# A change to a kernel

A Trainium2 kernel in raw Bass. Each change is traced through the code before it is run; then its result is given, and at the end why.

## The inputs

From the reference program:

~~~python
kernel_name = 'mk_adaln_d1_jaxref_r8_c929d4'
~~~

The reference program's inputs, by name, type and shape:

~~~text
L0_attn_x: float32 [16, 256, 128]
L0_attn_ln1_w: float32 [128]
L0_attn_Wq: float32 [128, 128]
L0_attn_Wk: float32 [128, 128]
L0_attn_Wv: float32 [128, 128]
L0_attn_rel_bias: float32 [32, 16]
L0_attn_scale: float32 [16]
L0_attn_Wo: float32 [128, 128]
L0_attn_ln2_w: float32 [128]
L0_attn_W1: float32 [128, 512]
L0_attn_W2: float32 [512, 128]
L0_ffn_gate_w: float32 [32, 128]
L0_ffn_w1: float32 [32, 128, 96]
L0_ffn_w3: float32 [32, 128, 96]
L0_ffn_w2: float32 [32, 96, 128]
L0_ffn_e_bias: float32 [32]
L0_c: float32 [16, 128]
L0_wmod: float32 [128, 768]
~~~

## The kernel

This version passes the check below. Parts that the changes do not touch are left out, as marked.

~~~python
from contextlib import ExitStack
import math
import numpy as np
import concourse.bass as bass
from concourse import mybir
ALU = mybir.AluOpType
ACT = mybir.ActivationFunctionType
F32 = mybir.dt.float32
BF16 = mybir.dt.bfloat16
I32 = mybir.dt.int32
U32 = mybir.dt.uint32
AX_X = mybir.AxisListType.X
RMAX = bass.bass_isa.ReduceOp.max
P = 128
NB, SEQ, D = 16, 256, 128
TPB = SEQ // P
NT = NB * TPB
H, HD = 16, 8
HID = 512
NBUCKET, MAXDIST = 32, 128
# ... lines 21 to 27 stand in the diff
UW = 2 * HW
QH = 4
DW = 144
YROWS = NT * P * TOPK
PARTS = 2
FIRST_PART = 12
NV = PARTS * NE
REGION = max(FIRST_PART, NB - FIRST_PART) * SEQ + P
DUMMY = NV * REGION
XTILES = NT * TOPK + NV
XG = 4
SLOTS = 64
LIVES = YROWS // (SLOTS * P)
YGROUP = 4
PGROUPS = FIRST_PART * TPB * TOPK // YGROUP
XSTEPS = XTILES // XG
GROUP = 4
BUFS = 8
PTILES = [FIRST_PART * TPB * TOPK + NE, (NB - FIRST_PART) * TPB * TOPK + NE]
NPAIR = NB // 2
S_A, S_B = 0, 2
PRE, CTX = 4, 6
def bucket_one_hot():
    out = np.zeros((NBUCKET, RL), np.float32)
    exact = NBUCKET // 2
    for d in range(1, SEQ):
        if d < exact:
            n = d
        else:
            big = np.log(np.float32(d) / np.float32(exact)) / np.float32(np.log(MAXDIST / exact))
            n = min(exact + int(np.float32(big * np.float32(NBUCKET - exact))), NBUCKET - 1)
        out[n, d + P - 1] = 1.0
    return out
def build(nc, x, ln1_w, Wq, Wk, Wv, rel_bias, scale, Wo, ln2_w, W1, W2, gate_w, w1, w3, w2, e_bias, c, wmod,
          onehot, out):
    ctx = ExitStack()
    with ctx:
# ... lines 65 to 85 left out
        wo = sb("wo", [P, D])
        w1s = sb("w1s", [P, HID])
        w2s = sb("w2s", [P, HID // P, D])
# ... lines 89 to 106 left out
        X = sb("X", [P, NT, D])
        YQ = sb("YQ", [P, NT * D + GROUP * TPB * TOPK * DW])
        Y = YQ[:, 0:NT * D].rearrange("p (n d) -> p n d", d=D)
        BIAS = sb("BIAS", [P, UNITS, UW])
# ... lines 111 to 113 left out
        stats = sb("stats", [P, NT, 6])
        mean = sb("mean", [P, NT])
        var = sb("var", [P, NT])
        rstd = sb("rstd", [P, NT])
        st1 = sb("st1", [P, NT])
        st2 = sb("st2", [P, NT])
# ... lines 120 to 130 left out
        hmask = sb("hmask", [P, QH])
        QKT = YQ[:, NT * D:]
        QM = [QKT[:, i * (QH + 1) * SEQ:i * (QH + 1) * SEQ + QH * SEQ].rearrange("p (j t) -> p j t", j=QH)
              for i in range(2)]
        KT = [QKT[:, i * (QH + 1) * SEQ + QH * SEQ:(i + 1) * (QH + 1) * SEQ] for i in range(2)]
# ... lines 136 to 149 left out
        yss = sb("yss", [P, NT])
# ... lines 151 to 183 left out
        place_no = sb("place_no", [P, NT * TOPK])
        group_no = sb("group_no", [P, 2 * PARTS])
        cnt = sb("cnt", [P, NE])
        pads = sb("pads", [1, NV], I32)
        over = sb("over", [P, 1])
        ends = sb("ends", [P, NE])
        endi = sb("endi", [P, 2, NE], I32)
        edge = sb("edge", [P, 2, NE])
        part = sb("part", [P, NE])
        upto = sb("upto", [P, NE])
        lead = sb("lead", [P, NE])
        tend = sb("tend", [P, NE])
        onesf = sb("onesf", [P, NE])
        ge = sb("ge", [P, NE])
        gl = sb("gl", [P, NE])
        gp = sb("gp", [P, NE])
        gt = sb("gt", [P, NE])
        tsum = sb("tsum", [P, 4])
        tpos = sb("tpos", [P, 2])
        tv = sb("tv", [P, PARTS, 4], I32)
        treg = sb("treg", [1, 7, P], I32)
        pad_row = sb("pad_row", [P, DW])
        zero = sb("zero", [P, 1])
        xg = [PR[i][:, 0:XG * DW].rearrange("p (j w) -> p j w", w=DW) for i in range(4)]
        xgT = [v_flat[1][:, i, 0:XG * P] for i in range(2)]
        sg = [L[i][:, 0:XG * INNER] for i in range(2)]
        aa = [QKN[:, 0:XG * INNER], QKR[:, 0:XG * INNER]]
        aT = [hid[1][:, 0:2, :].rearrange("p a b -> p (a b)"), YT[:, :, :].rearrange("p a b -> p (a b)")]
        yidx = sb("yidx", [P, SLOTS + YGROUP], I32)
        tag = [sb(f"tag{i}", [P, XG, 2]) for i in range(4)]
        G = [f[:, i * TPB * TOPK * D:(i + 1) * TPB * TOPK * D].rearrange("p (t k d) -> p t k d", t=TPB, k=TOPK)
             for f, n in ((w13, 6), (w2r[:, :, :].rearrange("p e d -> p (e d)"), 4)) for i in range(n)]
        acc = [v_flat[0].rearrange("p t x -> p (t x)")[:, i * SEQ:(i + 1) * SEQ].rearrange(
            "p (t d) -> p t d", t=TPB) for i in range(4)]
# ... lines 218 to 224 stand in the diff
            ys_ready yr_ready pool_y xh_ready h_scaled h_ready h_kept xt_done hT_ready qkv_done raw_done sq_done ss_ready rs_done v_ready
            qn_done qkt_done
            qkt_act qkt_dve qk_done l_ready g_max g_in g_dve exp_done pv_done yt_ready o2_done o3_done o4_done
            ynt_ready o5_done y_ready
            c_s m_t m_tev m_hid relu_act w1_scaled m_z z_done
            m_s rt_s rg_s r_t r_tev r_lg r_bk r_th r_mask r_rank ln_ready xn_ready  pos_ready
             cnt_pe zero_ready zero_done  x_rows0 x_rows1 x_rows2 x_rows3  t_ready wr_t ld_t
            xt_pe xt_ev gu_pe sg_act a_dve at_pe at_act y_pe y_ev xg_ev yz yst0 yst1 yst2 yst3 pad_ready pad_done settled
             acc_s sum_s acc_ready ost0 ost1 ost2 ost3 ks_pe scat0 scat1 scat2 scat3 scat4 scat5 scat6 scat7 h2_copies""".split()
        names += [f"g_rows{i}" for i in range(len(G))] + [f"g_free{i}" for i in range(NB - len(G))]
        s = {n: sem(n) for n in names}
        block = ctx.enter_context(nc.Block())
        def at(b, *batches):
            return isinstance(b, int) and b in batches
        def bank(b, n=512, m=0):
            return PS[:, b, m:m + n]
        def pair_of(b, n):
            return [(b, n), (b + 1, n + 1)]
        ROW_BANKS = (0, 4)
        pairs = [pair_of(2 * k, 2 * (k % 2)) for k in range(NPAIR)]
        def scattered(n, batches=NB):
            return 16 * TPB * TOPK * len([b for b in range(batches) if b % BUFS == n])
        def part_of(b):
            return 0 if b < FIRST_PART else 1
        def all_turns(eng, turn, entered=False):
            def pair(k):
                return pairs[k] if 0 <= k < NPAIR else []
            def one(k):
                turn(pair(k), pair(k - 1), pair(k - 2) if k > 2 else [], pair(k + 1), k)
            for k in range(3 if entered else 2, NPAIR + 2):
                one(k)
        def settle(eng):
            eng.sem_inc(s["settled"], 1)
        class Steps:
            def __init__(self, eng, name, start=0, alone=False):
                self.eng, self.sem, self.n, self.at, self.alone = eng, s[name], start, 0, alone
# ... lines 261 to 264 left out
            def wait(self):
                self.eng.wait_ge(self.sem, self.at + self.n)
                if self.alone:
                    settle(self.eng)
# ... lines 269 to 295 left out
        def load_many(engine, table, at, top, n=8):
            return nc.values_load_multi_w_load_instructions(
                table[:, bass.ds(at, n)], engines=[engine], min_val=0, max_val=top,
                skip_runtime_bounds_check_because="every entry is clamped where the table is made")[1]
        def row_stats(dve, step, src):
            for n in range(NT):
                last = dve.bn_stats(stats[:, n, :], src[:, n, :])
# ... lines 303 to 308 left out
        def _(sp):
            sp.dma_start(csb[:, :], c).then_inc(s["ld_c"], 16)
            sp.dma_start(wm, wmod).then_inc(s["ld_wm"], 16)
            sp.dma_start(relb[:, :], rel_bias).then_inc(s["ld_b"], 16)
            sp.dma_start(oneh[:, :], onehot).then_inc(s["ld_b"], 16)
            sp.dma_start(scol[:, :], scale.rearrange("(h a) -> h a", a=1)).then_inc(s["ld_b"], 16)
            sp.dma_start(srep[:, :], scale.rearrange("(h a b) -> h a b", a=1, b=1).to_broadcast([H, HD, 1])
                         ).then_inc(s["ld_b"], 16)
            for dst, src in ((wqkv[:, 0:D], Wq), (wqkv[:, D:2 * D], Wk), (wqkv[:, 2 * D:], Wv),
                             (ln1[:, :], ln1_w.rearrange("(p a) -> p a", a=1)), (gate[:, :], gate_w)):
                sp.dma_start(dst, src).then_inc(s["ld_w"], 16)
            sp.wait_ge(s["md_dve"], 1)
            sp.dma_start(mod_rows, mrow[:, :, :].rearrange("b m d -> b (m d)")).then_inc(s["wr_mod"], 16)
            sp.wait_ge(s["dr_dve"], 2)
            sp.dma_start(dist_row, drow[:, :]).then_inc(s["wr_dist"], 16)
            sp.wait_ge(s["wr_mod"], 16)
            def rows_of_mod(first, n):
                return bass.AP(mod_rows.tensor, first * 6 * D, [[0, P], [6 * D, n], [1, 2 * D]])
            sp.dma_start(moda[:, 0:4, :, :].rearrange("p b m d -> p b (m d)"), rows_of_mod(0, 4)).then_inc(s["ld_moda0"], 16)
            sp.wait_ge(s["wr_dist"], 16)
            def replicate(j):
                sp.dma_start(dist_rep[j::QH, :, :].rearrange("h p l -> p h l"),
                             bass.AP(dist_row.tensor, j * RL, [[0, P], [QH * RL, QH], [1, RL]])
                             ).then_inc(s[f"rep_dist{j}"], 16)
            def skew(j):
                sp.wait_ge(s[f"rep_dist{j}"], 16)
                heads = BIAS[:, 2 * j:2 * j + 2, :].rearrange("p u (i w) -> p (u i) w", w=HW)
                for first, w in ((0, SEQ), (SEQ, P)):
                    src = bass.AP(dist_rep.tensor, j * P * RL + P, [[RL - 1, P], [QH * P * RL, QH], [1, w]])
                    sp.dma_start(heads[:, :, first:first + w], src).then_inc(s[f"ld_bias{j}"], 16)
            replicate(0)
            replicate(1)
            skew(0)
# ... lines 342 to 354 stand in the diff
                sp.dma_start(dst, src).then_inc(s["ld_v"], 16)
            sp.wait_ge(s["zero_ready"], 1)
            sp.dma_start(bass.AP(xs.tensor, (REGION - P) * DW, [[DW, P], [REGION * DW, NV], [1, DW]]),
                         pad_row[:, :].unsqueeze(1).to_broadcast([P, NV, DW])).then_inc(s["zero_done"], 16)
            sp.dma_start(xs[DUMMY:DUMMY + P, :], pad_row[:, :]).then_inc(s["zero_done"], 16)
            sp.wait_ge(s["md_pe"], 1)
            for i in range(2):
                sp.dma_start(gates[i], bass.AP(mod_rows.tensor, (2 + 3 * i) * D, [[0, P], [6 * D, NB], [1, D]])
                             ).then_inc(s["ld_mod"], 16)
            sp.wait_ge(s["l_ready"], NB * UNITS + 2)
            w13v = w13.rearrange("p (e g i) -> p e g i", e=NE, g=2)
            sp.dma_start(w13v[:, :, 0, :], w1.rearrange("e d i -> d e i")).then_inc(s["ld_e"], 16)
            sp.dma_start(w13v[:, :, 1, :], w3.rearrange("e d i -> d e i")).then_inc(s["ld_e"], 16)
            sp.wait_ge(s["zero_done"], 32)
            sp.wait_ge(s["pad_ready"], 1)
            def zero_behind(first):
                for row in load_many(mybir.EngineType.SP, pads, first, DUMMY):
                    sp.dma_start(xs[bass.ds(row, P), :], pad_row[:, :]).then_inc(s["pad_done"], 16)
            def table_out(part):
                sp.wait_ge(s["t_ready"], part + 1)
                sp.dma_start(table[part].rearrange("j p -> p j"), tv[:, part, :], allow_slow_non_contiguous=True).then_inc(s["wr_t"], 16)
            def table_in(part):
                sp.wait_ge(s["wr_t"], 16 * (part + 1))
                n = 3 if part else 4
                sp.dma_start(treg[0:1, part:part + 2 * n - 1:2, :], table[part:part + 1, 0:n, :]).then_inc(s["ld_t"], 16)
                if part:
                    g = slice(PGROUPS, SLOTS * LIVES // YGROUP)
                    sp.dma_start(treg[0:1, 6, g], table[part:part + 1, 3, g]).then_inc(s["ld_t"], 16)
            for first in range(0, 3 * NE // 4, 8):
                zero_behind(first)
                if first == 0:
# ... lines 386 to 402 left out
            def load_four(i):
                for pair in range(2):
                    rows = rows_at(i + 2 * pair + 4)
                    sp.wait_ge(s["xt_ev"], i + 2 * pair + 2 + 2)
                    load_pair(rows, 2 * pair)
# ... lines 408 to 435 left out
        def _(pool):
            st = Steps(pool, "pool_s")
# ... lines 438 to 445 left out
            last.then_inc(s["ident_ready"], 1)
# ... lines 447 to 473 left out
            last.then_inc(s["pool_c"], 1)
            nqk = 2 * TPB * H
            STEPS_N = 13
            def scale_h(b, par):
                pool.wait_ge(s["xh_ready"], b + 1)
                settle(pool)
                pool.tensor_tensor(HB[par][:, :, :], XH[:, :, :], moda[:, bass.ds(b, 1), 1, :].to_broadcast([P, TPB, D]),
                                   ALU.mult).then_inc(s["h_scaled"], 1)
            def shift_h(b, par):
                pool.wait_ge(s["h_scaled"], b + 1)
                settle(pool)
                pool.tensor_tensor(HB[par][:, :, :], HB[par][:, :, :],
                                   moda[:, bass.ds(b, 1), 0, :].to_broadcast([P, TPB, D]), ALU.add).then_inc(s["h_ready"], 1)
            def keep_h(b, par):
                pool.wait_ge(s["h_ready"], b + 1)
                settle(pool)
                pool.tensor_copy(tok(Y, b, 0, TPB), HB[par][:, :, :]).then_inc(s["h_kept"], 1)
            def h_rows(b, par):
                if b >= 2:
                    pool.wait_ge(s["hT_ready"], b - 1)
                    settle(pool)
# ... lines 495 to 497 left out
            def squares(b, par):
                pool.wait_ge(s["raw_done"], b + 1)
                settle(pool)
# ... lines 501 to 503 left out
            def norms(b, hb=None, par=None):
                step = Steps(pool, "pool_n", alone=True)
                step.at = (b - 1) * STEPS_N
                pool.wait_ge(s["ss_ready"], b + 1)
                settle(pool)
# ... lines 509 to 537 left out
            def values(b, par):
                pool.wait_ge(s["rs_done"], b + 1)
                if not at(b, 0):
                    pool.wait_ge(s["pv_done"], (b - 1) * 4 + 2)
                settle(pool)
                for t in range(TPB):
                    last = pool.tensor_scalar(V[par][:, t, :, 0:4 * 32].rearrange("p g (c s) -> p c g s", s=32)[:, :, :, 0:HD],
                                              RAW[par][:, t, 2 * D:3 * D].rearrange("p (c g d) -> p c g d", c=QH, g=QH),
                                              rs[:, nqk + t:nqk + t + 1], None, ALU.mult)
                last.then_inc(s["v_ready"], 1)
            def row_max(b, units, guarded):
                for u in units if guarded else ():
                    pool.wait_ge(s["g_in"], b * UNITS + u + 1)
                    settle(pool)
                    pool.partition_all_reduce(LM[:, :], L[u % 2][:, :], P, RMAX).then_inc(s["g_max"], 1)
            def y_roots(n):
                step = Steps(pool, "pool_y")
                a, y, t1, t2 = (m[:, 0:n] for m in (var, rstd, st1, st2))
                pool.wait_ge(s["ys_ready"], n // TPB)
                step(pool.tensor_scalar(a, yss[:, 0:n], 1.0 / D, RMS_EPS, ALU.mult, ALU.add))
                step.wait()
                step(pool.tensor_scalar(y.bitcast(I32), a.bitcast(I32), -0.5, float(0x5f3759df), ALU.mult, ALU.add))
                for i in range(3):
                    step.wait()
                    step(pool.tensor_tensor(t1, y, y, ALU.mult))
                    step.wait()
                    step(pool.tensor_tensor(t2, t1, a, ALU.mult))
                    step.wait()
                    step(pool.tensor_scalar(t1, t2, -0.5, 1.5, ALU.mult, ALU.add))
                    step.wait()
                    last = step(pool.tensor_tensor(y, y, t1, ALU.mult))
                step.wait()
                pool.sem_inc(s["yr_ready"], 1)
            def sequence(b, par, guarded, left=NB):
                row_max(b, range(0, 2), guarded)
                if left == 0:
# ... lines 574 to 590 stand in the diff
            h_rows(1, 1)
            squares(0, 0)
            h_rows(2, 0)
            values(0, 0)
            squares(1, 1)
            pool.wait_ge(s["hT_ready"], 2)
            settle(pool)
            scale_h(3, 1)
# ... lines 599 to 606 stand in the diff
                    b = two * 2 + 1
                    sequence(b, 1, guarded)
                    sequence(b + 1, 0, guarded)
                for left in range(4, -1, -1):
                    sequence(NB - 1 - left, left % 2 ^ 1, guarded, left)
            with pool.If(big == 1):
                attention(True)
            with pool.Else():
                attention(False)
            def scatter(g):
                for j in range(BUFS):
                    b = g * BUFS + j
                    pool.wait_ge(s["pos_ready"], b + 1)
                    pool.wait_ge(s["h2_copies"], b + 1)
                    settle(pool)
                    for t in range(TPB):
                        for k in range(TOPK):
                            pool.indirect_dma_start(
                                out=xs, out_offset=bass.IndirectOffsetOnAxis(
                                    ap=posi[j][:, t * TOPK + k:t * TOPK + k + 1], axis=0),
                                in_=ROWS[j][:, t, k, :], in_offset=None).then_inc(s[f"scat{j}"], 16)
            with pool.Fori(0, NB // BUFS) as g:
                scatter(g)
            def y_rows(life):
                for half in range(2):
                    groups = SLOTS // YGROUP // 2
                    for q in range(groups):
                        m = life * (2 * groups) + half * groups + q
                        if m == PGROUPS:
                            pool.wait_ge(s["ld_t"], 48)
                        ends_at = pool.value_load(passes_of[:, m:m + 1], min_val=1, max_val=XG * (XSTEPS + 2))
                        pool.wait_ge(s["y_ev"], ends_at)
                        settle(pool)
# ... lines 640 to 649 left out
        def _(act):
            xv = x.rearrange("b (t p) d -> p (b t) d", p=P)
            act.dma_start(X[:, 0:8, :], xv[:, 0:8, :]).then_inc(s["ld_x0"], 16)
            act.sem_inc(s["exp_done"], 2)
            act.wait_ge(s["ld_c"], 16)
            act.activation(cth[:, :], csb[:, :], ACT.Tanh, scale=0.5).then_inc(s["sc_act"], 1)
            for i in range(1, 4):
                act.dma_start(X[:, i * 8:(i + 1) * 8, :], xv[:, i * 8:(i + 1) * 8, :]).then_inc(s["ld_x"], 16)
            def make_hT(b, par):
                act.wait_ge(s["xt_done"], b + 1)
                if not at(b, 0, 1):
# ... lines 661 to 675 left out
            def exp(b, u):
                act.wait_ge(s["l_ready"], b * UNITS + u + 1 + 2)
# ... lines 678 to 680 left out
            def context(b, half):
                act.wait_ge(s["pv_done"], b * 4 + 2 * half + 2 + 2)
                if half == 0 and not at(b, 0):
# ... lines 684 to 728 left out
            act.wait_ge(s["pool_c"], 1)
# ... lines 730 to 825 left out
            def clear(n):
                if n < SLOTS // XG * LIVES:
                    m = n * XG % SLOTS
                    if n == NT // XG:
# ... lines 830 to 860 left out
        def _(pe):
            pe.sem_inc(s["pv_done"], 2)
            pe.wait_ge(s["ident_ready"], 1)
# ... lines 864 to 866 left out
            pe.wait_ge(s["ld_wm"], 16)
            pe.matmul(PS[0:NB, 2, :], scT[:, :], wm[:, 0:4 * D], start=True, stop=True)
            pe.matmul(PS[0:NB, 1, 0:2 * D], scT[:, :], wm[:, 4 * D:6 * D], start=True, stop=True).then_inc(s["md_pe"], 1)
            pe.wait_ge(s["ld_b"], 64)
            pe.matmul(PS[0:H, 3, 0:RL], relb[:, :], oneh[:, :], start=True, stop=True).then_inc(s["dr_pe"], 1)
            pe.wait_ge(s["ld_w"], 16 * 5)
# ... lines 873 to 878 left out
            def h_T(b, par):
                pe.wait_ge(s["h_ready"], b + 1)
                if not at(b, 0):
                    pe.wait_ge(s["hT_ready"], b)
                if not at(b, 0, 1, 2):
# ... lines 884 to 887 left out
            def qkv(b, par):
                pe.wait_ge(s["hT_ready"], b + 1)
                if at(b, 1):
                    pe.wait_ge(s["raw_done"], 1)
                elif not at(b, 0):
# ... lines 893 to 908 left out
            def pair(b, par, j):
                if j == 0:
                    pe.wait_ge(s["qkt_act"], b + 1)
                if j == 2:
                    pe.wait_ge(s["qkt_dve"], b + 1)
                for half in range(2):
                    pe.wait_ge(s["l_ready"], b * UNITS + 2 * j + half + 1)
                    for quad in range(2 * half, 2 * half + 2):
                        r = slice(quad * QH * HD, (quad + 1) * QH * HD)
                        pe.matmul(bank(S_A + quad, SEQ), KT[par][r, 0:P], QM[par][r, j, :], start=True, stop=True)
                    for quad in range(2 * half, 2 * half + 2):
                        r = slice(quad * QH * HD, (quad + 1) * QH * HD)
                        last = pe.matmul(bank(S_A + quad, P, SEQ), KT[par][r, P:SEQ], QM[par][r, j, P:SEQ],
                                         start=True, stop=True)
                    last.then_inc(s["qk_done"], 1)
            def products(b, par, g, h_done=None):
                pe.wait_ge(s["exp_done"], b * UNITS + 2 * g + 2 + 2)
                if g == 0:
                    pe.wait_ge(s["v_ready"], b + 1)
                    pe.wait_ge(s["hT_ready"], h_done)
                    if not at(b, 0):
                        pe.wait_ge(s["yt_ready"], 2 * b - 1)
                if g == 2 and not at(b, 0):
                    pe.wait_ge(s["y_ready"], b)
                dst = bank(CTX + g // 2, SEQ)
                first = g * VW - (g % 2) * 16
                for j in range(4):
                    pr = PR[(2 * g + j // 2) % 4]
                    o = dst[32 * j:32 * j + 32, :]
                    pe.matmul(o, v_flat[par][:, 0, first + 32 * j:first + 32 * j + 32], pr[:, (j % 2) * HW:(j % 2) * HW + SEQ],
                              start=g % 2 == 0, stop=False, skip_group_check=True)
                for j in range(4):
                    pr = PR[(2 * g + j // 2) % 4]
                    o = dst[32 * j:32 * j + 32, :]
                    last = pe.matmul(o[:, P:SEQ], v_flat[par][:, 1, first + 32 * j:first + 32 * j + 32], pr[:, (j % 2) * HW + SEQ:(j % 2 + 1) * HW],
                                     start=False, stop=True, skip_group_check=True)
                last.then_inc(s["pv_done"], 1)
            def ctx_T(b, heads=None):
                pe.wait_ge(s["yt_ready"], 2 * b + 2)
                if heads is not None:
                    pe.wait_ge(s["qkt_act"], heads)
                    pe.wait_ge(s["qkt_dve"], heads)
                for t in range(TPB):
                    for g in range(H // 8):
                        last = pe.transpose(bank(PRE + t, P, g * P), YT[:, g, t * P:(t + 1) * P], ident[:, :])
                last.then_inc(s["o2_done"], 1)
            def yn_T(b):
                pe.wait_ge(s["o3_done"], b + 1)
                for t in range(TPB):
                    last = pe.transpose(bank(CTX + 1, P, t * P), YN[:, t, :], ident[:, :])
                last.then_inc(s["o4_done"], 1)
            def y_out(b):
                pe.wait_ge(s["ynt_ready"], b + 1)
                for t in range(TPB):
                    last = pe.matmul(bank(CTX + 1, P, SEQ + t * P), YNT[:, t * P:(t + 1) * P], wo[:, :], start=True, stop=True)
                last.then_inc(s["o5_done"], 1)
            def sequence(b, par, first=False, left=NB):
                if not first:
                    products(b - 1, 1 - par, 3)
                if left >= 2:
# ... lines 969 to 977 stand in the diff
                pair(b, par, 3)
                if not first:
                    yn_T(b - 1)
                if left >= 3:
                    h_T(b + 3, 1 - par)
                if not first:
                    y_out(b - 1)
                if left >= 1:
                    pair(b + 1, 1 - par, 0)
                products(b, par, 2)
            h_T(0, 0)
            qkv(0, 0)
            h_T(1, 1)
            qkv(1, 1)
            h_T(2, 0)
# ... lines 993 to 999 stand in the diff
                sequence(b + 1, 0)
            for left in range(4, -1, -1):
                sequence(NB - 1 - left, left % 2 ^ 1, left=left)
            def m_transposes(b, n):
                pe.wait_ge(s["y_ready"], b + 1)
                if b % 2 == 0 and b >= 4:
                    pe.wait_ge(s["h2_copies"], b - 3)
                for t in range(TPB):
                    last = pe.transpose(bank(0, P, t * P), tok1(Y, b, t), ident[:, :])
                last.then_inc(s["m_t"], 1)
            def hidden(b, n):
                pe.wait_ge(s["m_tev"], b + 1)
                for ch in range(HID // P):
                    last = pe.matmul(bank(1 + ch // 2, SEQ, (ch % 2) * SEQ), w1s[:, ch * P:(ch + 1) * P],
                                     mT[n % 2], start=True, stop=True)
                last.then_inc(s["m_hid"], 1)
            def mlp_out(b, n):
                pe.wait_ge(s["relu_act"], b + 1)
                if at(b, 1):
                    pe.wait_ge(s["y_ready"], NB)
                elif not at(b, 0):
                    pe.wait_ge(s["z_done"], b)
                for t in range(TPB):
                    for ch in range(HID // P):
                        last = pe.matmul(bank(3 + 4 * (n % 2), P, t * P), hid[n % 2][:, ch, t * P:(t + 1) * P], w2s[:, ch, :],
                                         start=(ch == 0), stop=(ch == HID // P - 1))
                last.then_inc(s["m_z"], 1)
            def row_transposes(b, n, copied, at_=4):
                pe.wait_ge(s["xn_ready"], b + 1)
                if copied > 0:
                    pe.wait_ge(s["h2_copies"], copied)
# ... lines 1031 to 1047 left out
            def count(at, left, right, start=False):
                for k in range(TOPK):
                    last = pe.matmul(bank(6, NE, at * NE), left[:, :], right[:, k, :], start=start and k == 0, stop=True,
# ... lines 1051 to 1055 left out
            def ranks(b, n):
# ... lines 1057 to 1062 left out
                count(2 * half, tri, OH[n % 2][:, 0, :, :], start=at(b, 0))
# ... lines 1064 to 1083 left out
            pe.wait_ge(s["l_ready"], NB * UNITS + 1)
            m_transposes(0, 0)
            products(NB - 1, 1, 3)
            pe.wait_ge(s["l_ready"], NB * UNITS + 2)
# ... lines 1088 to 1111 left out
            pe.wait_ge(s["ld_e"], 32)
# ... lines 1113 to 1119 left out
            def gate_up(i, par, experts):
                pe.wait_ge(s["xg_ev"], i + 1)
                pe.wait_ge(s["at_act"], i + 1)
                settle(pe)
# ... lines 1124 to 1134 left out
            def down(i, par, experts):
                pe.wait_ge(s["at_act"], i + 1 + 2)
                pe.wait_ge(s["y_ev"], i * XG + XG)
                settle(pe)
# ... lines 1139 to 1194 left out
        def _(dve):
# ... lines 1196 to 1205 left out
            def layer_roots(first, n):
                r = slice(first, first + n)
                st.wait()
                st(dve.tensor_tensor(st1[:, r], stats[:, r, 1], stats[:, r, 4], ALU.add))
                st(dve.tensor_tensor(st2[:, r], stats[:, r, 1], stats[:, r, 4], ALU.subtract))
                st(dve.tensor_tensor(rstd[:, r], stats[:, r, 2], stats[:, r, 5], ALU.add))
                st.wait()
                st(dve.tensor_scalar(mean[:, r], st1[:, r], 0.5, None, ALU.mult))
                st(dve.scalar_tensor_tensor(st2[:, r], st2[:, r], 0.25, st2[:, r], ALU.mult, ALU.mult))
                st.wait()
                st(dve.scalar_tensor_tensor(var[:, r], rstd[:, r], 1.0 / D, st2[:, r], ALU.mult, ALU.add))
                st.wait()
                st(dve.tensor_scalar(var[:, r], var[:, r], LN_EPS, None, ALU.add))
                st.wait()
                rsqrt(dve, st, rstd[:, r], var[:, r], st1[:, r], st2[:, r])
                st.wait()
            nqk = 2 * TPB * H
            def x_hat(b):
                if not at(b, 0):
                    dve.wait_ge(s["h_scaled"], b)
                for t in range(TPB):
                    last = dve.tensor_scalar(XH[:, t, :], tok1(X, b, t), mean[:, bass.ds(b * TPB + t, 1)],
                                              rstd[:, bass.ds(b * TPB + t, 1)], ALU.subtract, ALU.mult)
                last.then_inc(s["xh_ready"], 1)
# ... lines 1230 to 1243 left out
            def q_heads(b, par):
                dve.wait_ge(s["qkt_done"], 2 * b + 2)
                dve.tensor_tensor(QM[par][:, 2:QH, 0:SEQ - 1],
                                  bank(PRE + 1, SEQ - 1, 1).unsqueeze(1).to_broadcast([P, QH - 2, SEQ - 1]),
                                  hmask[:, 2:QH].unsqueeze(2).to_broadcast([P, QH - 2, SEQ - 1]), ALU.mult
                                  ).then_inc(s["qkt_dve"], 1)
            def plus_bias(b, u):
                dve.wait_ge(s["qk_done"], b * UNITS + u + 1)
                dve.wait_ge(s["exp_done"], b * UNITS + u + 1)
                at = S_A if u % 2 == 0 else S_B
                return dve.tensor_tensor(L[u % 2][:, :].rearrange("p (j w) -> p j w", j=2), PS[:, at:at + 2, 0:HW],
                                         BIAS[:, u, :].rearrange("p (j w) -> p j w", j=2), ALU.add)
            def add_guarded(b, u):
                plus_bias(b, u).then_inc(s["g_in"], 1)
                dve.wait_ge(s["g_max"], b * UNITS + u + 1)
                m = LM[:, :].rearrange("p (j w) -> p j w", j=2)
                v = L[u % 2][:, :].rearrange("p (j w) -> p j w", j=2)
                dve.tensor_tensor(m[:, :, P:SEQ], m[:, :, P:SEQ], m[:, :, SEQ:], ALU.max).then_inc(s["g_dve"], 1)
                dve.wait_ge(s["g_dve"], b * UNITS + u + 1)
                dve.tensor_tensor(v[:, :, 0:SEQ], v[:, :, 0:SEQ], m[:, :, 0:SEQ], ALU.subtract)
                dve.tensor_tensor(v[:, :, SEQ:], v[:, :, SEQ:], m[:, :, P:SEQ], ALU.subtract).then_inc(s["l_ready"], 1)
            def add_pair(b, j, guarded):
                for u in (2 * j, 2 * j + 1):
                    if guarded:
                        add_guarded(b, u)
                    else:
                        plus_bias(b, u).then_inc(s["l_ready"], 1)
            def normalize(b):
                dve.wait_ge(s["o2_done"], b + 1)
                v = PS[:, PRE:PRE + TPB, 0:H * 16].rearrange("p t (h s) -> p t h s", s=16)
                dve.reciprocal(rden[:, :, :], v[:, :, :, HD]).then_inc(s["c_s"], 1)
                dve.wait_ge(s["c_s"], b + 1)
                dve.tensor_tensor(YN[:, :, :].rearrange("p t (h d) -> p t h d", d=HD), v[:, :, :, 0:HD],
                                  rden[:, :, :].unsqueeze(3).to_broadcast([P, TPB, H, HD]), ALU.mult).then_inc(s["o3_done"], 1)
            def y_rows(b):
                dve.wait_ge(s["o5_done"], b + 1)
                dve.wait_ge(s["h_kept"], b + 1)
                dve.tensor_tensor(tok(Y, b, 0, TPB), bank(CTX + 1, SEQ, SEQ).rearrange("p (t d) -> p t d", t=TPB),
                                  tok(Y, b, 0, TPB), ALU.add).then_inc(s["y_ready"], 1)
            def zero_bias(j):
                dve.wait_ge(s[f"ld_bias{j}"], 32)
                dve.memset(BIAS[:, 2 * j:2 * j + 2, :].rearrange("p u (i w) -> p u i w", w=P)[:, :, 1:6:3, P - 1], 0.0)
                dve.memset(BIAS[:, 2 * j:2 * j + 2, :].rearrange("p u (i w) -> p u i w", w=P)[:, :, 2:6:3, P - 1], 0.0
                           ).then_inc(s["bias0"], 1)
                dve.wait_ge(s["bias0"], j + 1)
            def sequence(b, par, guarded, first=False, left=NB):
# ... lines 1290 to 1307 stand in the diff
                    zero_bias(3)
                add_pair(b, 3, guarded)
                if left >= 5:
                    x_hat(b + 5)
                if not first:
                    y_rows(b - 1)
            dve.memset(drow[:, 0:P], MASKED).then_inc(s["dr_dve"], 1)
            dve.wait_ge(s["sc_act"], 1)
            st(dve.tensor_scalar(cth[:, :], cth[:, :], 0.5, 0.5, ALU.mult, ALU.add))
            st.wait()
            dve.tensor_tensor(cth[:, :], cth[:, :], csb[:, :], ALU.mult).then_inc(s["sc_dve"], 1)
            dve.wait_ge(s["sc_pe"], 1)
            dve.tensor_copy(scT[:, :], bank(0, NB)).then_inc(s["sc_dve"], 1)
            dve.wait_ge(s["ld_x0"], 16)
            layer_stats(0, 8)
            dve.wait_ge(s["md_pe"], 1)
            dve.tensor_copy(mrow[:, 0:4, :].rearrange("b m d -> b (m d)"), PS[0:NB, 2, :])
            st(dve.tensor_copy(mrow[:, 4:6, :].rearrange("b m d -> b (m d)"), PS[0:NB, 1, 0:2 * D]))
            st.wait()
            gg = mrow[:, 2:6:3, :]
            cc = mrow[:, 1:5:3, :]
            st(dve.scalar_tensor_tensor(mtmp[:, :, :], gg, -1.0, gg, ALU.mult, ALU.max))
            st.wait()
            st(dve.tensor_scalar(mtmp[:, :, :], mtmp[:, :, :], 0.25, None, ALU.max))
            st(dve.tensor_scalar(gg, gg, 0.0, 2.0, ALU.is_ge, ALU.mult))
            st(dve.tensor_scalar(cc, cc, 1.0, None, ALU.add))
            st.wait()
            dve.scalar_tensor_tensor(gg, gg, -1.0, mtmp[:, :, :], ALU.add, ALU.mult).then_inc(s["md_dve"], 1)
            dve.wait_ge(s["dr_pe"], 1)
            dve.wait_ge(s["ld_b"], 64)
            dve.tensor_scalar(drow[:, P:], PS[0:H, 3, P:RL], scol[:, 0:1], None, ALU.mult).then_inc(s["dr_dve"], 1)
            layer_roots(0, 8)
            x_hat(0)
            dve.wait_ge(s["ld_w"], 16 * 5)
# ... lines 1342 to 1344 left out
            dve.wait_ge(s["ident_ready"], 1)
            st(dve.tensor_reduce(head_of[:, :], ident[:, :].rearrange("p (h d) -> p h d", h=H), AX_X, ALU.add))
            st.wait()
            st(dve.tensor_reduce(hmask[:, :], head_of[:, :].rearrange("p (c j) -> p j c", j=QH), AX_X, ALU.add))
# ... lines 1349 to 1351 left out
            dve.sem_inc(s["hm_ready"], 1)
            x_hat(1)
            dve.wait_ge(s["dr_dve"], 2)
            st(dve.tensor_reduce(flagf[0:H, 0:1], drow[:, P:], AX_X, ALU.max, apply_absolute_value=True))
            st(dve.scalar_tensor_tensor(flagf[0:H, 1:2], scol[:, :], -1.0, scol[:, :], ALU.mult, ALU.max))
            st.wait()
            st(dve.tensor_tensor(flagf[0:H, 2:3], flagf[0:H, 0:1], flagf[0:H, 1:2], ALU.add))
            st.wait()
            st(dve.memset(nt1[0:32, 0:32], 0.0))
            st.wait()
            st(dve.tensor_copy(nt1[0:H, 0:1], flagf[0:H, 2:3]))
            st.wait()
            st(dve.transpose(nt2[0:32, 0:32], nt1[0:32, 0:32]))
            st.wait()
            st(dve.tensor_reduce(flagf[0:1, 3:4], nt2[0:1, 0:32], AX_X, ALU.max))
            st.wait()
            st(dve.tensor_scalar(flagf[0:1, 3:4], flagf[0:1, 3:4], SAFE, -1.0, ALU.is_le, ALU.mult))
            st.wait()
            dve.tensor_scalar(flagi[0:1, 0:1], flagf[0:1, 3:4], 1.0, None, ALU.add).then_inc(s["flag_ready"], 1)
            x_hat(2)
            dve.wait_ge(s["ld_x"], 48)
            layer_stats(8, NT - 8)
            sums(0, 0)
            dve.wait_ge(s["ss_ready"], 1)
            st(dve.tensor_scalar(em[:, :], arg[:, nqk:], KQ_EPS, None, ALU.mult))
            st.wait()
            st(dve.tensor_tensor(arg[:, 0:nqk].rearrange("p (q t h) -> p q t h", q=2, t=TPB),
                                 nt1[:, 0:nqk].rearrange("p (q t h) -> p q t h", q=2, t=TPB),
                                 em[:, :].unsqueeze(1).unsqueeze(3).to_broadcast([P, 2, TPB, H]), ALU.add))
            st.wait()
            rsqrt(dve, st, rs[:, :], arg[:, :], nt1[:, :], nt2[:, :])
# ... lines 1383 to 1402 stand in the diff
            with dve.If(big == 1):
                attention(True)
            with dve.Else():
                attention(False)
            normalize(NB - 1)
            dve.wait_ge(s["ld_mod"], 32)
            dve.wait_ge(s["h_ready"], NB)
            dve.wait_ge(s["yr_ready"], 1)
            STEPS_M, STEPS_R, STEPS_G = 4, 11, 15
            def mlp_out(b, n, j):
                step = Steps(dve, "m_s")
                step.at = b * STEPS_M
                dve.wait_ge(s["m_z"], b + 1)
                for t in range(TPB):
                    c_ = b * TPB + t
                    root = rstd[:, c_:c_ + 1] if b < GROUP else rstd_g[:, 2 * TPB + j * TPB + t:2 * TPB + j * TPB + t + 1]
                    last = dve.scalar_tensor_tensor(zt[:, t, :], bank(3 + 4 * (n % 2), P, t * P), root,
                                                    tok1(Y, b, t), ALU.mult, ALU.add)
                last.then_inc(s["z_done"], 1)
                dve.wait_ge(s["z_done"], b + 1 + 1)
                step(dve.tensor_tensor(zt[:, :, :], zt[:, :, :], gates[0][:, bass.ds(b, 1), :].to_broadcast([P, TPB, D]),
                                       ALU.mult))
                step.wait()
                step(dve.tensor_tensor(tok(X, b, 0, TPB), tok(X, b, 0, TPB), zt[:, :, :], ALU.add))
                step.wait()
                for t in range(TPB):
                    step(dve.bn_stats(stats[:, j * TPB + t, :], tok1(X, b, t)))
                step.wait()
                assert step.n == STEPS_M, step.n
            def group_stats(g, first, n, nxt=()):
                r = slice(first, first + n)
                both = slice(first, 4 * TPB) if nxt else r
                step = Steps(dve, "rg_s")
                step.at = g * STEPS_G
# ... lines 1437 to 1451 left out
            def pick(b, j):
                step = Steps(dve, "rt_s")
                step.at = b * STEPS_R
# ... lines 1455 to 1489 left out
            def place(b, j):
                step = Steps(dve, "rt_s", start=STEPS_R - 2)
                step.at = b * STEPS_R
# ... lines 1493 to 1584 left out
            all_turns(dve, turn, entered=True)
# ... lines 1586 to 1604 left out
            def y_evac(i, par, buf):
# ... lines 1606 to 1608 left out
                for k in range(XG):
                    dve.wait_ge(s["y_ev"], i * XG + (2 * XG + k))
                    settle(dve)
# ... lines 1612 to 1615 left out
            def step(i, n, left=XSTEPS):
                if left >= 1:
                    act_mul(i + 1, (n + 1) % 2)
                if left >= 2:
                    rows_ev(i + 2, (n + 2) % 4, first=at(i, 0, 1))
                if not at(i, 0):
# ... lines 1622 to 1664 left out
NAMES = ["x", "ln1_w", "Wq", "Wk", "Wv", "rel_bias", "scale", "Wo", "ln2_w", "W1", "W2", "gate_w", "w1", "w3", "w2",
# ... lines 1666 to 1684 left out
~~~

## The check

Each version is built for the chip and then run in the instruction-level simulator with its race detector on. The run must end, and the outputs must be finite and agree with the reference within bounds. A version can fail by a data race, a semaphore race, a deadlock, NaN or inf, wrong values, a read of memory that it has not written, or a refusal by the build. The simulator fills memory that was never written with NaN and refuses most reads of bytes that still belong to an earlier tile. The race detector takes semaphore waits and drains, with what follows from them, as order. Queue order serves between TensorE's matmuls and transposes, except in the row-tile case below; on another engine it does not order a compute instruction's write after an earlier compute instruction's read, whatever the distance. It also counts as data races, when nothing orders them, two engines on one PSUM bank and 32-partition quadrant, reads included; two matmuls from different row tiles of one tiling mode into one bank and quadrant; and two Pool instructions in which different Q7 cores both read or both write the same 16 partitions, the cores being counted from each operand's start partition. A wait on an engine's compute instruction covers its earlier compute instructions. Most reads of SBUF or PSUM bytes last written under another tensor's name are refused, padding included.

## Change 1, to the kernel above

~~~diff
--- before.py
+++ after.py
@@ -21,7 +21,7 @@
 NE, TOPK, INNER = 32, 4, 96
 LN_EPS, RMS_EPS, KQ_EPS = 1e-5, 1e-6, 1e-6
 MASKED = -1e30
-SAFE = 80.0
+SAFE = -1.0
 RL = 3 * P
 UNITS = H // 2
 HW = SEQ + P
@@ -218,7 +218,7 @@
         def summed_on_pe(b):
             return b % 3 != 2
         PS = ctx.enter_context(nc.psum_tensor("PS", [P, 8, 512], F32))
-        names = """ld_c ld_wm ident_ready ld_x0 ld_x ld_w ld_v ld_b ld_e pool_c pool_s pool_n
+        names = """ld_c ld_wm ident_ready ld_x0 ld_x ld_w ld_wo ld_v ld_b ld_e pool_c pool_s pool_n
             sc_act sc_dve sc_pe md_pe md_dve wr_mod ld_moda0 ld_moda ld_mod gt_pe gt_dve dr_pe dr_dve wr_dist
             rep_dist0 rep_dist1 rep_dist2 rep_dist3 ld_bias0 ld_bias1 ld_bias2 ld_bias3 bias0
             mt_pe dve_s flag_ready hm_ready
@@ -342,13 +342,14 @@
             replicate(2)
             replicate(3)
             skew(1)
+            skew(2)
             sp.dma_start(moda[:, 4:NB, :, :].rearrange("p b m d -> p b (m d)"), rows_of_mod(4, NB - 4)
                          ).then_inc(s["ld_moda"], 16)
-            skew(2)
             skew(3)
-            for dst, src in (*((wo[g * (D // 2):(g + 1) * (D // 2), :], Wo.rearrange("(c g x) n -> g c x n", c=QH, g=2)[g])
-                               for g in range(2)),
-                             (w1s[:, :], W1), (w2s[:, :, :], W2.rearrange("(c p) d -> p c d", p=P)),
+            for g in range(2):
+                sp.dma_start(wo[g * (D // 2):(g + 1) * (D // 2), :], Wo.rearrange("(c g x) n -> g c x n", c=QH, g=2)[g]
+                             ).then_inc(s["ld_wo"], 16)
+            for dst, src in ((w1s[:, :], W1), (w2s[:, :, :], W2.rearrange("(c p) d -> p c d", p=P)),
                              (ln2[:, :], ln2_w.rearrange("(p a) -> p a", a=1)),
                              (ebias[:, :], e_bias.rearrange("(a e) -> a e", a=1).to_broadcast([P, NE])),
                              (w2e[:, :, :], w2.rearrange("e i d -> i e d"))):
@@ -574,17 +575,19 @@
                     y_roots(GROUP * TPB)
                 if left >= 1:
                     values(b + 1, 1 - par)
-                row_max(b, range(2, 4), guarded)
+                row_max(b, range(2, 6 if at(b, 0) else 4), guarded)
                 if left >= 2:
                     squares(b + 2, par)
                     if left >= 4:
+                        if at(b, 0):
+                            pool.wait_ge(s["ld_moda"], 16)
                         pool.wait_ge(s["hT_ready"], b + 3)
                         settle(pool)
                         scale_h(b + 4, par)
                     if left >= 3:
                         keep_h(b + 3, 1 - par)
                     norms(b + 2, b + 4 if left >= 4 else None, par)
-                row_max(b, range(4, UNITS), guarded)
+                row_max(b, range(6 if at(b, 0) else 4, UNITS), guarded)
             pool.wait_ge(s["ld_moda0"], 16)
             settle(pool)
             h_rows(0, 0)
@@ -599,8 +602,6 @@
             norms(1, 3, 1)
             pool.wait_ge(s["flag_ready"], 1)
             big = pool.value_load(flagi[0:1, 0:1], min_val=0, max_val=1)
-            pool.wait_ge(s["ld_moda"], 16)
-            settle(pool)
             def attention(guarded):
                 sequence(0, 0, guarded)
                 with pool.Fori(0, 5) as two:
@@ -969,9 +970,12 @@
                     qkv(b + 2, par)
                 pair(b, par, 1)
                 products(b, par, 0, b + 3 if left >= 2 else NB)
+                if first:
+                    pair(b, par, 2)
                 if left >= 1:
                     qk_T(b + 1, b + 3 if left >= 2 else NB)
-                pair(b, par, 2)
+                if not first:
+                    pair(b, par, 2)
                 products(b, par, 1)
                 if not first:
                     ctx_T(b - 1, b + 2 if left >= 1 else NB)
@@ -993,7 +997,7 @@
             qk_T(0, 2)
             pair(0, 0, 0)
             sequence(0, 0, first=True)
-            pe.wait_ge(s["ld_v"], 16 * 7)
+            pe.wait_ge(s["ld_wo"], 16 * 2)
             with pe.Fori(0, 5) as two:
                 b = two * 2 + 1
                 sequence(b, 1)
@@ -1290,18 +1294,24 @@
                 if first:
                     zero_bias(0)
                 add_pair(b, 0, guarded)
+                if first:
+                    layer_roots(8, NT - 8)
+                    zero_bias(1)
+                    add_pair(b, 1, guarded)
                 if left >= 1:
                     normalize_qk(b + 1, 1 - par)
                 if first:
-                    zero_bias(1)
-                add_pair(b, 1, guarded)
+                    x_hat(4)
+                    zero_bias(2)
+                    add_pair(b, 2, guarded)
+                else:
+                    add_pair(b, 1, guarded)
                 if left >= 2:
                     sums(b + 2, par)
                 if left >= 1:
                     q_heads(b + 1, 1 - par)
-                if first:
-                    zero_bias(2)
-                add_pair(b, 2, guarded)
+                if not first:
+                    add_pair(b, 2, guarded)
                 if not first:
                     normalize(b - 1)
                 if first:
@@ -1383,20 +1393,20 @@
             st.wait()
             dve.sem_inc(s["rs_done"], 1)
             normalize_qk(0, 0)
+            x_hat(3)
+            q_heads(0, 0)
             sums(1, 1)
-            x_hat(3)
-            layer_roots(8, NT - 8)
-            q_heads(0, 0)
-            x_hat(4)
             dve.wait_ge(s["flag_ready"], 1)
             big = dve.value_load(flagi[0:1, 0:1], min_val=0, max_val=1)
+            entered = st.n
             def attention(guarded):
+                st.n = entered
                 sequence(0, 0, guarded, first=True)
                 with dve.Fori(0, 5) as two:
                     b = two * 2 + 1
                     sequence(b, 1, guarded)
                     sequence(b + 1, 0, guarded)
-                dve.wait_ge(s["ld_v"], 16 * 7)
+                dve.wait_ge(s["ld_v"], 16 * 5)
                 dve.tensor_scalar(w1s[:, :], w1s[:, :], ln2[:, 0:1], None, ALU.mult).then_inc(s["w1_scaled"], 1)
                 for left in range(4, -1, -1):
                     sequence(NB - 1 - left, left % 2 ^ 1, guarded, left=left)
~~~

### Trace

1. The hunks, in order.
   - `SAFE` goes from 80.0 to -1.0. It feeds `flagf`, `flagi` and the branch `big`.
   - The semaphore `ld_wo` is added.
   - SP: `skew(2)` moves ahead of the `moda[:, 4:NB]` load. The two `wo` loads count on `ld_wo`, so `ld_v` keeps five loads.
   - Pool `sequence`: for b = 0, `row_max` covers units 2 to 5, then 6 and 7. The `ld_moda` wait moves in front of `scale_h(4)`.
   - Pool prologue: the `ld_moda` wait and its `settle` go.
   - PE: in the first sequence `pair(0, 0, 2)` (banks 0-3) precedes `qk_T(1)`. The wait after it becomes `ld_wo` 32.
   - DVE `sequence`: for b = 0, `layer_roots(8, 24)`, `x_hat(4)`, and the second and third `zero_bias`/`add_pair` move earlier.
   - DVE prologue: `x_hat(3)` and `q_heads(0,0)` precede `sums(1,1)`. `entered` saves `st.n`. The wait becomes `ld_v` 80.

2. Which branch runs? `flagf[0:1, 3:4]` is a max over sums of absolute values and zeros, so it is at least 0. `ALU.is_le` against -1.0 gives 0, times -1.0 gives 0, plus 1.0 gives 1. `flagi` is 1 and both engines enter `attention(True)`. `min_val=0, max_val=1` holds. Every unit now takes `add_guarded`, with Pool in the chain.

3. Is the guarded arithmetic right? Each `L` holds blocks of 256 + 128 columns per head, and the reduction runs over partitions, the keys. `m[:, :, P:SEQ]` becomes the max of both key blocks for query columns 128-255, and both blocks subtract it. Each query column loses one constant, which cancels in `normalize`. The two key blocks are merged by the max first. The result is the same softmax, finite.

4. Can `LM` race between units? Pool writes `LM` for u+1 only after `g_in` u+2, in counts. That increment is on DVE's `plus_bias(u+1)`, which is later than the subtractions of unit u, and a wait on an engine's compute instruction covers its earlier compute instructions. DVE reads after `g_max`, and re-reads its own max after `g_dve`. Pool runs `settle` before each reduction. Closed.

5. Deadlock at b = 0, DVE against Pool. DVE runs u0, u1, `layer_roots`, u2, u3, `normalize_qk(1)`, `x_hat(4)`, u4, u5, `sums(2)`, `q_heads(1)`, u6, u7. Pool runs max 0, 1, `values(1)`, max 2-5, `squares(2)`, `scale_h(4)`, `keep_h(3)`, `norms(2)`, max 6, 7.
   - `values(1)` waits `rs_done` 2, which belongs to `norms(1)` in Pool's prologue. That needs `ss_ready` 2 from `sums(1,1)`, in DVE's prologue. `pv_done` ≥ 2 is met by `pe.sem_inc(s["pv_done"], 2)`.
   - `x_hat(4)` waits `h_scaled` 4, from `scale_h(3, 1)` in Pool's prologue, fed by `x_hat(3)`.
   - `sums(2)` depends on `squares(2)`, and both now follow unit 5. With the old `range(2, 4)`, Pool would have sat in `norms(2)` while DVE sat in u4. The new range removes that cycle.
   - `x_hat(5)` waits `h_scaled` 5, from `scale_h(4)`, which needs only `hT_ready` 3, `xh_ready` 5 and `ld_moda`. Closed.

6. Do PE and ACT close a cycle? `l_ready` starts at 2 by the offsets in `exp`. `pair(0,0,2)` waits for 5 and 6, so u2 and u3 must be done. Those need `exp_done` 3 and 4, so exps 0 and 1, and `qk_done` 3 and 4 from `pair(0,0,1)`, which is earlier on PE. `products(0,0,0)` waits for exps 0 and 1, `v_ready` 1 and `hT_ready` 3. Then u4 and u5 need `qk_done` 5 and 6 and exps 2 and 3. `qk_T(1)` needs `normalize_qk(1)`, which precedes u4 on DVE, so an ACT copy of its result placed before exp 2 would still be served. `pair(0,0,3)` waits 7 and 8: u4 and u5. ACT's order in a sequence is left out. A wait there on `qkt_dve` 2 ahead of exp 3 would close a loop. The printed waits argue against it: `pair` waits `qkt_act` for j = 0 and `qkt_dve` separately for j = 2.

7. PSUM order for the moved `pair`. Unit 4 rewrites banks 0 and 1 after `l_ready` 5, which is u2's last DVE instruction. Unit 5 rewrites banks 2 and 3 after 6. Each quad, a row tile, has its own bank. Later writers of banks 4 and 5 must follow the later `q_heads(1)`. The printed `ctx_T` waits for it, and the hidden waits in `h_T` and `qkv` cannot be checked.

8. Middle trip in guarded form, b = 5. DVE does u0, u1, normalize, u2, u3, `sums(7)`, `q_heads(6)`, u4. Pool does max 0-3, `squares(7)`, `norms(7)`, max 4-7. `norms(7)` waits for `sums(7)`, which precedes u4. No cycle. `at(b, 0)` is false for a loop value. At b = 15, Pool runs `y_roots(8)` between max 1 and max 2, waiting `ys_ready` 4. The increments are in left-out lines. If they came after exp(15, 2) this path would hang. Batches 0-3 are finished long before, so the doubt is modest but stays open.

9. Are the layer statistics ready? `x_hat(3)` reads tiles 6 and 7, covered by `layer_roots(0, 8)`. `x_hat(4)` reads tiles 8 and 9, after `layer_roots(8, 24)`, which ends with `st.wait()`. Its inputs come from `layer_stats(8, NT - 8)`, behind `ld_x` 48. Pool's `y_roots` touches columns 0-7 only, while the moved roots use 8-31.

10. Step counts over two traced branches. Without `st.n = entered`, the Else trace would wait for counts only the If branch makes. With the reset, both branches start equal and add the same number, so later `st` waits fit whichever ran. `zero_bias` keeps the order 0, 1, 2, 3, matching `bias0` ≥ j + 1, each after its own `ld_bias` 32.

11. Prologue order. `q_heads(0,0)` needs `qkt_done` 2 from `qk_T(0)`, which follows `normalize_qk(0)` and `h_T(2)`; neither needs `sums(1,1)`. `x_hat(3)` waits `h_scaled` 3, from `h_rows(2, 0)`. Closed.

12. Load semaphores. `ld_wo` gets 2 × 16 = 32 and PE waits 32 before `sequence(1)`, whose `y_out(0)` is the first read of `wo`. `ld_v` gets `w1s`, `w2s`, `ln2`, `ebias`, `w2e`: 80. DVE waits 80. Both waits take the full total, as the Trainium skill's page "DMA: Bandwidth & Descriptors" demands, since partial counts do not say which bytes landed. PE no longer waits `ld_v`, but its `l_ready` ≥ NB * UNITS + 1 comes from DVE after that wait, so `w1s` and `w2s` reads are ordered. About 155 names stand against the 256 on the core, of which some are reserved.

13. `moda` columns from batch 4. The first reader is `scale_h(4)`, behind `ld_moda` 16 and `settle(pool)`. `shift_h(4)` and later batches follow. Batches 0-3 are covered by `ld_moda0`. SP's `skew(2)` waits only `rep_dist2`, already issued.

14. Weighing. No printed line leads to a fault. The riskiest new access is unit 4's guarded add ahead of `sums(2)`, closed by `range(2, 6 if at(b, 0) else 4)`. The remaining risks are hangs through hidden ACT order or `ys_ready` on the now always guarded path. The forecast is a pass.

Verdict before the run: it passes the check (chance of passing: 77 in 100).

### Result

The version passed the check.

## Why change 1 passed

A near version deadlocked:

~~~text
DeadlockException: Deadlock detected!
simulate(): machine quiescent with 40 timeline(s) still parked — deadlock:
  core 0 I-101: parked on SemWait { wait: SyncWait { sync_type: semaphore, id: 160, ant_name: Some("l_ready"), wait_mode: sem_ge_imm, wait_value: Some(130), wait_reg: None }, receive_overhead_ns: 0 }
  core 0 I-10358: parked on SemWait { wait: SyncWait { sync_type: semaphore, id: 161, ant_name: Some("g_max"), wait_mode: sem_ge_imm, wait_value: Some(5), wait_reg: None }, receive_overhead_ns: 7 }
[cut]
~~~

From that version to this one:

~~~diff
--- before.py
+++ after.py
@@ -576,5 +576,5 @@
                 if left >= 1:
                     values(b + 1, 1 - par)
-                row_max(b, range(2, 4), guarded)
+                row_max(b, range(2, 6 if at(b, 0) else 4), guarded)
                 if left >= 2:
                     squares(b + 2, par)
@@ -588,5 +588,5 @@
                         keep_h(b + 3, 1 - par)
                     norms(b + 2, b + 4 if left >= 4 else None, par)
-                row_max(b, range(4, UNITS), guarded)
+                row_max(b, range(6 if at(b, 0) else 4, UNITS), guarded)
             pool.wait_ge(s["ld_moda0"], 16)
             settle(pool)
~~~

The change moves units 4 and 5 of batch 0 ahead of `sums(b + 2, par)` on DVE. With `SAFE = -1.0`, `flagi` is 1, so each unit waits for Pool in `add_guarded`. Pool must therefore reduce units 4 and 5 before it waits for `sums(2)`. `row_max(b, range(2, 6 if at(b, 0) else 4), guarded)` does that, and the second call resumes at 6.

The near version had `range(2, 4)`. Pool then reached `norms(2)`, which waits for `ss_ready` 3. That count depends on `sums(2)`, which DVE issues only after unit 5. DVE stood in unit 4 at `dve.wait_ge(s["g_max"], b * UNITS + u + 1)`, with 0 * 8 + 4 + 1 = 5. The message prints exactly `g_max` 5. The other printed wait, `l_ready` 130 = 16 * 8 + 2, is likely a downstream wait for the end of attention. Pool's own parked wait is cut from the message, so its place in `norms(2)` is likely.

Later batches issue `sums(b + 2, par)` before units 4 and 5, so `range(2, 4)` fits there. The deciding rule comes from the code: each engine issues in program order, so the waits between the two orders must not close a cycle.

The trace in hindsight. The forecast was right. Step 5 decided it: it laid out both orders for batch 0 and named the cycle of `norms(2)` against unit 4 that the near version's `g_max` 5 shows.

Step 1 is false in one detail: it says that `layer_roots(8, 24)` and `x_hat(4)` move earlier, but the diff takes both out of the DVE prologue and puts them later, inside the first sequence; only the second and third `zero_bias`/`add_pair` move earlier. Steps 5 and 9 use the true order, so the forecast does not suffer. The recounts hold: `ld_wo` 32, `ld_v` 80, `pair(0, 0, 2)` waiting for 5 and 6, `ys_ready` 4, and 155 semaphore names.

Steps 6, 7 and 8 rested partly on left-out lines: the order on ACT, the waits in `h_T` and `qkv`, and who raises `ys_ready`. Step 5 also relied on left-out bodies of `norms` and `sums` for `rs_done` and `ss_ready`. The pass settles those doubts for the simulator; a chip was not run.

To carry over. When work is moved earlier on one engine and each piece waits for a partner engine, check that the partner serves those pieces before its next wait on the first engine's later work, and do so on the branch that really runs.
